# A change to a kernel

A Trainium2 kernel in raw Bass. Each change is traced through the code before it is run; then its result is given, and at the end why.

## The inputs

From the reference program:

~~~python
kernel_name = 'mk_conv_preact_d2_conv_nchw256_r2_909901'
_drawn_inputs = setup_inputs
def setup_inputs(seed: int=0):
    np.random.seed(seed)
    _w = jnp.asarray
    def _rec_inputs():
        import jax
        import jax.numpy as jnp
        _gk = jax.random.key(seed)
        x = -0.000125 + 0.9999 * jax.random.normal(jax.random.fold_in(_gk, 1), (2, 128, 128, 128), jnp.float32)
        return x
    x = _rec_inputs()
    def _L0_conv_setup():
        import jax, jax.numpy as jnp
        import numpy as np
        DIM = 128
        NUM_HEADS = 16
        WS = 8
        key = jax.random.key(seed)
        ks = jax.random.split(key, 6)
        B, C, H, W = (2, DIM, 128, 128)
        std = 1.0 / np.sqrt(C)
        x = jax.random.normal(ks[0], (B, C, H, W), dtype=jnp.float32)
        ac_w = jax.random.normal(ks[1], (C,), dtype=jnp.float32) * std
        ac_b = jax.random.normal(ks[2], (C,), dtype=jnp.float32) * 0.01
        qkv_w = jax.random.normal(ks[3], (3 * C, C), dtype=jnp.float32) * std
        proj_w = jax.random.normal(ks[4], (C, C), dtype=jnp.float32) * std
        proj_b = jax.random.normal(ks[5], (C,), dtype=jnp.float32) * 0.01
        return {'x': x, 'ac_w': ac_w, 'ac_b': ac_b, 'qkv_w': qkv_w, 'proj_w': proj_w, 'proj_b': proj_b}
    _L0_conv_all = _L0_conv_setup()
    _L0_conv_in = {k: v for k, v in _L0_conv_all.items() if k in ('ac_w', 'ac_b', 'qkv_w', 'proj_w', 'proj_b')}
    del _L0_conv_all
    def _L1_conv_setup():
        import jax, jax.numpy as jnp
        import numpy as np
        key = jax.random.key(seed)
        k1, k2, k3 = jax.random.split(key, 3)
        B, C, H, Wd = (16, 128, 56, 56)
        inp = jax.random.normal(k1, (B, C, H, Wd), dtype=jnp.float32)
        W = jax.random.normal(k2, (C, C, 3, 3), dtype=jnp.float32) / np.sqrt(C * 9)
        bias = jax.random.uniform(k3, (C, 1, 1), dtype=jnp.float32)
        return {'inp': inp, 'W': W, 'bias': bias}
    _L1_conv_all = _L1_conv_setup()
    _L1_conv_in = {k: v for k, v in _L1_conv_all.items() if k in ('W', 'bias')}
    del _L1_conv_all
    return {'x': x, 'L0_conv_ac_w': _L0_conv_in['ac_w'], 'L0_conv_ac_b': _L0_conv_in['ac_b'], 'L0_conv_qkv_w': _L0_conv_in['qkv_w'], 'L0_conv_proj_w': _L0_conv_in['proj_w'], 'L0_conv_proj_b': _L0_conv_in['proj_b'], 'L1_conv_W': _L1_conv_in['W'], 'L1_conv_bias': _L1_conv_in['bias']}
def setup_inputs(seed=0):
    import zlib
    import numpy as np
    out = dict(_drawn_inputs(seed))
    spreads = {}
    factors = {'L0_conv_ac_b': 40.345, 'L0_conv_proj_b': 5.661}
    for name, (base, spread) in spreads.items():
        noise = np.random.default_rng([zlib.crc32(name.encode()), seed]).standard_normal(out[name].shape)
        drawn = base * np.exp(spread * noise) if base else spread * noise
        out[name] = jnp.asarray(drawn.astype(out[name].dtype))
    for name, factor in factors.items():
        out[name] = (out[name] * factor).astype(out[name].dtype)
    return out
~~~

## The kernel

This version passes the check below. Parts that the changes do not touch are left out, as marked.

~~~python
from contextlib import ExitStack
import concourse.bass as bass
from concourse import mybir
F32 = mybir.dt.float32
F16 = mybir.dt.float16
ALU = mybir.AluOpType
ACT = mybir.ActivationFunctionType
AX = mybir.AxisListType
P = 128
BATCH = 2
C = 128
SIDE = 128
PIX = SIDE * SIDE
HEADS, HD, WS = 16, 8, 8
WIN = WS * WS
GROUPS, GC = 32, 4
EPS = 1e-5
UW = 8
UT = UW * WIN
UCOL = UW * WS
ACROSS = SIDE // UCOL
UNITS = PIX // UT
HR, HG, HJ = 2, 4, 2
PAIRS = UW // 2
EACH = UW // PAIRS
PARTS = 3
ROWS = HJ * HD * PARTS
HROWS = HD * PARTS
HP = HEADS // 2
VC = 4 * HD
HALF = 256
BUFS = 3
FIRST = 5
LAST = 3
G_MAX = 6.0
PAIR_MAX = 4096.0
QKV_SCALE = PAIR_MAX / (G_MAX * C)
CONV_SCALE = 256.0
TINY = 1e-12
CROWS = 8
CUNITS = SIDE // CROWS
XROWS = CROWS + 1
RING = 2 * CROWS + 2
OUTS = 3
WIDE = SIDE + 2
TAPS = 9
PLANES = 4
ROW_TAPS = 3
MATS = PLANES * ROW_TAPS
LOADS = 8
AHEAD = 8
def build(nc, x, ac_w, ac_b, qkv_w, proj_w, proj_b, conv_w, conv_b, out):
    stackd = nc.dram_tensor("stack_scratch", [BUFS, 2, P, PARTS, UT], F16, kind="Internal").ap()
    ctx = ExitStack()
    with ctx:
        def sb(name, shape, dt=F32):
            return ctx.enter_context(nc.sbuf_tensor(name, shape, dt))
        img = sb("img", [P, SIDE, SIDE])
        k_pl = sb("k_pl", [P, BUFS, HG, UT], F16)
        q_bd = sb("q_bd", [P, BUFS, HR, HG, HJ, UT], F16)
        v_ext = sb("v_ext", [P, BUFS, UW, HP // HJ, HJ + 1, VC // 2])
        g_both = sb("g_both", [P, BUFS * UT])
        g_hi, g_lo = (g_both[:, :].bitcast(F16)[:, k * BUFS * UT:(k + 1) * BUFS * UT].rearrange("p (s t) -> p s t", s=BUFS)
                      for k in range(2))
        w_hi = sb("w_hi", [P, 3, P], F16)
        w_lo = sb("w_lo", [P, 3, P], F16)
        pw = sb("pw", [P, P])
        c_hi = sb("c_hi", [P, MATS, P], F16)
        c_lo = sb("c_lo", [P, MATS, P], F16)
        adds = sb("adds", [P, HJ, VC])
        ident = sb("ident", [P, P])
        share = sb("share", [P, P])
        vecs = sb("vecs", [P, 4])
        st = sb("st", [P, UNITS, 6])
        sc = sb("sc", [P, 24])
        cf = sb("cf", [P, 12])
        am = sb("am", [P, 8])
        ws = sb("ws", [P, 8])
        m_all = sb("m_all", [P, 2, HEADS, PAIRS])
        m_pair = sb("m_pair", [PAIRS * HEADS, 2, P], F16)
        late_probs = sb("late_probs", [P, 2, 1024])
        work = sb("work", [P, 9984])
        def part(at, n):
            return work[:, at:at + n]
        aff = part(0, 512)
        gpre = part(512, 512)
        g32 = part(1024, 512)
        qk = part(1536, 1024).bitcast(F16).rearrange("p (s t) -> p s t", s=4)
        probs = [part(2560, 2 * 1024).rearrange("p (s t) -> p s t", s=2), late_probs]
        guess = [part(4608 + HALF * h, HALF) for h in range(2)]
        o_n = part(5120, 512)
        res = part(5632, 512)
        quot = [part(6420 + 2 * HALF * h, 2 * HALF) for h in range(2)]
        scaled = [quot[h][:, 0:HALF] for h in range(2)]
        near = [quot[h][:, HALF:2 * HALF] for h in range(2)]
        cx = g_both[:, 0:XROWS * WIDE].rearrange("p (r c) -> p r c", r=XROWS)
        plane = [part(i * XROWS * (SIDE // 2), XROWS * (SIDE // 2)).rearrange("p (r c) -> p r c", r=XROWS) for i in range(PLANES)]
        x_both = part(2304, PLANES * RING * (SIDE // 2)).bitcast(F16).rearrange("p (k i r c) -> p k i r c", k=2, i=PLANES, r=RING)
        x_hi, x_lo = x_both[:, 0, :, :, :], x_both[:, 1, :, :, :]
        c_out = [part(6912 + i * 1024, 1024).rearrange("p (r c) -> p r c", r=CROWS) for i in range(OUTS)]
        kept = [late_probs[:, e, :].rearrange("p (r c) -> p r c", r=CROWS) for e in range(2)]
        raw_qkv = part(0, 384).rearrange("p (t c) -> p t c", t=3)
        raw_proj = part(384, 128)
        raw_conv = part(640, C * TAPS).rearrange("p (i k) -> p i k", k=TAPS)
        mixed = part(1792, 2 * ROW_TAPS * C).rearrange("p (m k i) -> p m k i", m=2, k=ROW_TAPS)
        outer = part(2560, ROW_TAPS * C).rearrange("p (k i) -> p k i", k=ROW_TAPS)
        middle = part(2944, ROW_TAPS * C).rearrange("p (k i) -> p k i", k=ROW_TAPS)
        ones = work[0:2, 3328:3328 + P]
        ps = ctx.enter_context(nc.psum_tensor("ps", [P, 8, 512], F32))
        S_B, ST_B, PV_B, GA, GB = 0, 2, 4, 6, 7
        M_B = PV_B + 1
        NORM = 0
        names = {}
        def sem(name, per=1):
            s = ctx.enter_context(nc.semaphore(name))
            names[name] = (s, per)
            return s
# ... lines 118 to 123 left out
        q_sent = sem("q_sent", 32); k_sent = sem("k_sent", 32)
        q_in = sem("q_in", 64); k_in = sem("k_in", 32)
        s_done = sem("s_done", 4); max_done = sem("max_done", 4)
        mt_done = sem("mt_done"); m_hi_done = sem("m_hi_done"); m_lo_done = sem("m_lo_done")
# ... lines 128 to 138 left out
        w_in = sem("w_in"); x_in = [sem(f"x_in{i}") for i in range(LOADS)]; kept_done = sem("kept_done")
        pool_set = sem("pool_set"); pe_step = sem("pe_step"); act_step = sem("act_step")
        dve_step = sem("dve_step"); coef_ready = sem("coef_ready"); pads_zero = sem("pads_zero")
        aggr_done = sem("aggr_done"); gmean_done = sem("gmean_done"); dev_done = sem("dev_done")
        gvar_done = sem("gvar_done"); var_done = sem("var_done"); root_done = sem("root_done")
        amax_done = sem("amax_done"); diag_done = sem("diag_done"); scaled_done = sem("scaled_done")
        COUNTED = [n for n in names if n not in (
            "w_in kept_done pool_set pe_step act_step dve_step coef_ready pads_zero "
            "amax_done diag_done scaled_done aggr_done gmean_done dev_done gvar_done var_done root_done".split()) and not n.startswith("x_in")]
        def after(eng, s, unit, k=None):
            name = next(n for n, (h, _) in names.items() if h is s)
            per = names[name][1]
            eng.wait_ge(s, unit * per + (AHEAD * per + (per if k is None else k)))
        def pixels(u):
            return (u // ACROSS) * WS, (u % ACROSS) * UCOL
        block = ctx.enter_context(nc.Block())
        def iterations(b, one, late=None, at=0):
            for i in range(-FIRST, UNITS + LAST):
                if i == at and late:
                    late()
                one(i, i % BUFS, lambda lead: 0 <= i + lead < UNITS)
        def conv_units(one):
            for t in range(CUNITS):
                one(t, t == 0, t == CUNITS - 1)
        def carries(b, t):
            return b * (CUNITS // 2 - 1) + (t - 1) // 2
        def ring_rows(t):
            at = CROWS * (t % 2)
            return slice(at + (1 if t == 0 else 2), at + RING - CROWS)
        def new_rows(t):
            return slice(0 if t == 0 else 1, XROWS)
        def column(t, s):
            return cx[:, new_rows(t), s:s + SIDE - 1:2]
        def outputs(buf, s):
            return buf.rearrange("p r (c e) -> p (r c) e", e=2)[:, :, s]
        def halves(buf):
            return buf.rearrange("p r (c e) -> p e (r c)", e=2)
        def v_heads(c, e):
            return ps[64 * e:64 * e + 64, GA, :].rearrange("p (a c k j d) -> p a c k j d", a=PAIRS, c=2, j=HJ, d=HD)[:, :, c, :, :, :]
        def v_columns(c, e, buf):
            return v_ext[64 * c:64 * c + 64, buf, e:UW:2, :, 0:HJ + 1:HJ, HD * c:HD * c + HD]
        A_SLOPE, A_OFF, A_MEAN, C_SLOPE, C_OFF, C_MINUS = 0, 1, 2, 3, 4, 5
        S_QKV, S_CONV, R_QKV, R_CONV, R_EXP, R_RES, R_MINUS = 0, 1, 2, 3, 4, 5, 6
        @block.sync
        def _(sp):
            sp.dma_start(raw_qkv, qkv_w.rearrange("(t d) c -> d t c", t=3)).then_inc(w_in, 16)
            for c in range(2):
                sp.dma_start(raw_proj.rearrange("o (a j c d) -> o a j c d", j=HJ, c=2, d=HD)[:, :, :, c, :],
                             proj_w.rearrange("o (a c j d) -> o a c j d", c=2, j=HJ, d=HD)[:, :, c, :, :]).then_inc(w_in, 16)
            sp.dma_start(raw_conv, conv_w.rearrange("o i h w -> o i (h w)")).then_inc(w_in, 16)
            for i, v in enumerate((ac_w, ac_b, proj_b)):
                sp.dma_start(vecs[:, i:i + 1], v.rearrange("(c a) -> c a", a=1)).then_inc(w_in, 16)
            sp.dma_start(vecs[:, 3:4], conv_b.rearrange("c a b -> c (a b)")).then_inc(w_in, 16)
            rows = SIDE // LOADS
            for i in range(LOADS):
                sp.dma_start(img[:, rows * i:rows * i + rows, :], x[0, :, rows * i:rows * i + rows, :]).then_inc(x_in[i], 16)
            sp.wait_ge(pool_set, 9)
            for b in range(BATCH):
                def write(which, d, md, lo, sent):
                    after(sp, lo, d)
                    to = stackd[md, which]
                    sp.dma_start(to[:, 0:2, :], qk[:, 2 * which:2 * which + 2, :]).then_inc(sent, 16)
                    sp.dma_start(to[:, 2, :], qk[:, 1 + which, :]).then_inc(sent, 16)
                def queries_in(d, md):
                    after(sp, q_sent, d)
                    after(sp, st_done, d - BUFS)
                    after(sp, q_in, d - 1)
                    q_rows = stackd[md, 0].rearrange("(r g j d) s t -> r j (d s) g t", r=HR, g=HG, j=HJ)
                    for r in range(HR):
                        for j in range(HJ):
                            at = 64 * r + HROWS * j
                            sp.dma_start(q_bd[at:at + HROWS, md, r, :, j, :], q_rows[r, j]).then_inc(q_in, 16)
                def keys_in(d, md):
                    after(sp, k_sent, d)
                    after(sp, st_done, d - BUFS)
                    after(sp, k_in, d - 1)
                    k_rows = stackd[md, 1].rearrange("(r g a) s t -> r (a s) g t", r=HR, g=HG)
                    for r in range(HR):
                        sp.dma_start(k_pl[64 * r:64 * r + ROWS, md, :, :], k_rows[r]).then_inc(k_in, 16)
                def maxima(d, md):
                    after(sp, m_lo_done, d)
                    after(sp, st_done, d - BUFS)
                    for r in range(HR):
                        for k in range(2):
                            at = 64 * r + ROWS + k
                            sp.dma_start(q_bd[at:at + 1, md, r, :, :, :].rearrange("o g j (a t) -> o (g j a) t", a=PAIRS),
                                         m_pair[32 * r:32 * r + 32, k, :]).then_inc(m_in, 16)
                def one(i, m, live):
                    n = i + b * UNITS
                    if live(3):
                        queries_in(n + 3, (m + 3) % BUFS)
                        keys_in(n + 3, (m + 3) % BUFS)
                    if live(2):
                        maxima(n + 2, (m + 2) % BUFS)
                    if live(4):
                        after(sp, q_in, n + 1)
                        write(0, n + 4, (m + 4) % BUFS, q_lo_done, q_sent)
                        after(sp, k_in, n + 1)
                        write(1, n + 4, (m + 4) % BUFS, k_lo_done, k_sent)
                iterations(b, one)
                def refill(t, event):
                    sp.dma_start(img[:, t * CROWS:t * CROWS + CROWS, :],
                                 x[b + 1, :, t * CROWS:t * CROWS + CROWS, :]).then_inc(event, 16)
                def conv_one(t, top, bottom):
                    n = t + b * CUNITS
                    more = b + 1 < BATCH
                    if more and t == CUNITS - 4:
                        after(sp, cx_done, (b + 1) * CUNITS - 1)
                        sp.wait_ge(kept_done, 2)
                        for e in range(2):
                            refill(CUNITS - 2 + e, x_in[e])
                    after(sp, cadd_done, n)
                    after(sp, out_done, n - 1)
                    sp.dma_start(out[b, :, t * CROWS:t * CROWS + CROWS, :], c_out[n % OUTS][:, :, :]).then_inc(out_done, 16)
                    if more and t < CUNITS - 2:
                        after(sp, cx_done, n + 1)
                        after(sp, next_in, t - 1)
                        refill(t, next_in)
                conv_units(conv_one)
            after(sp, out_done, BATCH * CUNITS - 1)
        @block.gpsimd
        def _(pool):
            g = nc.gpsimd
            g.memset(ident[:, :], 0.0).then_inc(pool_set, 1)
            pool.wait_ge(pool_set, 1)
            g.memset(share[:, :], 1.0 / GC).then_inc(pool_set, 1)
            pool.wait_ge(pool_set, 2)
            g.memset(ones[:, :], 1.0).then_inc(pool_set, 1)
            pool.wait_ge(pool_set, 3)
            g.memset(m_all[:, 1, :, :], 0.0).then_inc(pool_set, 1)
            pool.wait_ge(pool_set, 4)
            g.affine_select(out=ident[:, :], in_=ident[:, :], compare_op=ALU.not_equal, fill=1.0,
                            base=0, pattern=[[-1, P]], channel_multiplier=1).then_inc(pool_set, 1)
            pool.wait_ge(pool_set, 5)
            sv = share[:, :].rearrange("p (a c) -> p a c", c=GC)
            g.affine_select(out=sv, in_=sv, compare_op=ALU.is_ge, fill=0.0,
                            base=0, pattern=[[-GC, GROUPS], [0, GC]], channel_multiplier=1).then_inc(pool_set, 1)
            pool.wait_ge(pool_set, 6)
            g.affine_select(out=sv, in_=sv, compare_op=ALU.is_ge, fill=0.0,
                            base=GC - 1, pattern=[[GC, GROUPS], [0, GC]], channel_multiplier=-1).then_inc(pool_set, 1)
            pool.wait_ge(pool_set, 7)
            g.memset(q_bd[:, :, :, :, :, :].bitcast(F32), 0.0).then_inc(pool_set, 1)
            pool.wait_ge(pool_set, 8)
            g.memset(k_pl[:, :, :, :], -PAIR_MAX).then_inc(pool_set, 1)
            pool.wait_ge(pool_set, 9)
            g.memset(v_ext[:, :, :, :, :, :], 0.0).then_inc(pool_set, 1)
            pool.wait_ge(pool_set, 10)
            g.memset(adds[:, :, :], 0.0).then_inc(pool_set, 1)
            pool.wait_ge(pool_set, 11)
            for j in range(HJ):
                for c in range(2):
                    at = 2 * HD * j + HD * c
                    g.memset(adds[64 * c:64 * c + 64, j, at:at + HD], 1.0).then_inc(pool_set, 1)
                    pool.wait_ge(pool_set, 12 + 2 * j + c)
            for b in range(BATCH):
                def quotient(d, h):
                    after(pool, quot_out, d, h + 1)
                    after(pool, proj_done, d - 1)
                    g.tensor_scalar(near[h], near[h], -2.0, None, ALU.add).then_inc(less_done, 1)
                    after(pool, less_done, d, h + 1)
                    g.tensor_tensor(o_n[:, HALF * h:HALF * h + HALF], near[h], scaled[h], ALU.mult).then_inc(o_done, 1)
                def one(i, m, live):
                    n = i + b * UNITS
                    if live(-2):
                        quotient(n - 2, 1)
                    if live(3):
                        after(pool, g_hi_done, n + 3)
                        g.tensor_tensor(g_lo[:, (m + 3) % BUFS, :], g32, g_hi[:, (m + 3) % BUFS, :], ALU.subtract).then_inc(g_lo_done, 1)
                    if live(-3):
                        row, col = pixels(i - 3)
                        here = img[:, bass.ds(row, WS), bass.ds(col, UCOL)]
                        after(pool, res_done, n - 3)
                        g.tensor_tensor(here, here, res.rearrange("p (r c) -> p r c", r=WS), ALU.add).then_inc(x1_done, 1)
                    if live(-1):
                        quotient(n - 1, 0)
                def last_unit():
                    residual(CUNITS - 1, b * CUNITS - 1, True)
                iterations(b, one, late=last_unit if b else None, at=-FIRST)
                def residual(t, n, spared):
                    c = outputs_view(n)
                    x1 = (kept[t - CUNITS + 2] if spared and t >= CUNITS - 2 else img[:, t * CROWS:t * CROWS + CROWS, :])
                    x1 = x1.rearrange("p r (c e) -> p (r c) e", e=2)
                    after(pool, sums_out, n)
                    if t < CUNITS - 4:
                        after(pool, planes_done, n + 3, 2)
                    g.tensor_tensor(c[:, :, 0], c[:, :, 0], x1[:, :, 0], ALU.add).then_inc(cadd_done, 1)
                    if t < CUNITS - 4:
                        after(pool, planes_done, n + 3, 4)
                    g.tensor_tensor(c[:, :, 1], x1[:, :, 1], c[:, :, 1], ALU.subtract).then_inc(cadd_done, 1)
                def outputs_view(n):
                    return c_out[n % OUTS].rearrange("p r (c e) -> p (r c) e", e=2)
                def conv_one(t, top, bottom):
                    n = t + b * CUNITS
                    more = b + 1 < BATCH
                    if more and top:
                        after(pool, x1_done, (b + 1) * UNITS - 1)
                        for e in range(2):
                            r0 = (CUNITS - 2 + e) * CROWS
                            g.tensor_copy(kept[e], img[:, r0:r0 + CROWS, :]).then_inc(kept_done, 1)
                        pool.wait_ge(kept_done, 2)
                    if not bottom or not more:
                        residual(t, n, more)
                conv_units(conv_one)
        @block.scalar
        def _(act):
            a = nc.scalar
            for n in COUNTED:
                s, per = names[n]
                act.sem_inc(s, AHEAD * per)
            def root(k):
                act.wait_ge(var_done, k + 1)
                a.activation(sc[:, 5:6], sc[:, 4:5], ACT.Sqrt).then_inc(root_done, 1)
            act.wait_ge(pe_step, 3)
            a.copy(w_hi[:, :, :], ps[:, 0, 0:3 * P].rearrange("p (t d) -> p t d", t=3)).then_inc(act_step, 1)
            act.wait_ge(pe_step, 4)
            a.copy(pw[:, :], ps[:, 1, 0:P]).then_inc(act_step, 1)
            for j in range(MATS // 4):
                act.wait_ge(pe_step, 5 + j)
                a.copy(c_hi[:, 4 * j:4 * j + 4, :], ps[:, 2 + j, :].rearrange("p (t d) -> p t d", d=P)).then_inc(act_step, 1)
            for b in range(BATCH):
                root(2 * b)
                act.preload_act_table_set("natural_log_exp_and_others")
                def exps(d, p):
                    h = p // 2
                    after(act, st_done, d, p + 1)
                    after(act, pv_done, d - 1, 2 * h + 2)
                    a.activation(probs[h][:, p % 2, :], ps[:, ST_B:ST_B + 2, :].rearrange("p w t -> p (w t)"), ACT.Exp,
                                 scale=ws[:, R_EXP:R_EXP + 1]).then_inc(exp_done, 1)
                def guesses(d, h):
                    after(act, pv_done, d, 2 * h + 2)
                    after(act, quot_out, d - 1, h + 1)
                    a.activation(guess[h], ps[:, PV_B + h, HALF:2 * HALF], ACT.Ln).then_inc(ln_done, 1)
                    after(act, ln_done, d, h + 1)
                    a.activation(guess[h], guess[h], ACT.Exp, scale=-1.0).then_inc(guess_done, 1)
                def one(i, m, live):
                    n = i + b * UNITS
                    if live(-1):
                        exps(n - 1, 3)
                    if live(4):
                        after(act, g32_done, n + 4)
                        after(act, v_done, n + 4 - BUFS)
                        a.copy(g_hi[:, (m + 4) % BUFS, :], g32).then_inc(g_hi_done, 1)
                    if live(-2):
                        after(act, proj_done, n - 2)
                        after(act, x1_done, n - 3)
                        a.activation(res.rearrange("p (y n x) -> p n y x", y=WS, n=UW),
                                     ps[:, GB, :].rearrange("p (n y x) -> p n y x", y=WS, n=UW), ACT.Identity,
                                     scale=ws[:, R_RES:R_RES + 1], bias=vecs[:, 2:3]).then_inc(res_done, 1)
                    if live(-1):
                        guesses(n - 1, 1)
                    if live(0):
                        exps(n, 0)
                    if live(2):
                        if b == 0 and i + 2 == 0:
                            act.wait_ge(pool_set, 10)
                        after(act, v_done, n + 2)
                        after(act, pv_done, n + 2 - BUFS)
                        for c, e in ((0, 0), (0, 1), (1, 0), (1, 1)):
                            a.copy(v_columns(c, e, (m + 2) % BUFS), v_heads(c, e)).then_inc(v_out, 1)
                    if live(0):
                        exps(n, 1)
                    if live(3):
                        after(act, k_done, n + 3)
                        after(act, k_sent, n + 2)
                        a.copy(qk[:, 2, :], ps[:, GB, :]).then_inc(k_hi_done, 1)
                    if live(1):
                        after(act, mt_done, n + 1)
                        after(act, m_in, n)
                        a.mul(m_pair[:, 0, :], ps[0:PAIRS * HEADS, M_B, 0:P], 1.0 / PAIR_MAX).then_inc(m_hi_done, 1)
                    if live(3):
                        after(act, q_done, n + 3)
                        after(act, q_sent, n + 2)
                        a.copy(qk[:, 1, :], ps[:, GA, :]).then_inc(q_hi_done, 1)
                    if live(0):
                        exps(n, 2)
                        guesses(n, 0)
                iterations(b, one, late=(lambda: bases(b * CUNITS - 1)) if b else None, at=-FIRST)
                root(2 * b + 1)
                def bases(n):
                    after(act, conv_done, n, 2)
                    after(act, out_done, n - OUTS)
                    for e, (col, bias) in enumerate(((R_CONV, vecs[:, 3:4]), (R_MINUS, cf[:, C_MINUS:C_MINUS + 1]))):
                        a.activation(outputs(c_out[n % OUTS], e), ps[:, PLANES * (n % 2) + 1, :], ACT.Identity,
                                     scale=ws[:, col:col + 1], bias=bias).then_inc(base_out, 1)
                def conv_one(t, top, bottom):
                    n = t + b * CUNITS
                    def normed(t, n):
                        after(act, planes_done, n - 1)
                        last = XROWS - (1 if t == CUNITS - 1 else 0)
                        r = slice(new_rows(t).start, last)
                        a.activation(cx[:, r, 1:1 + SIDE], img[:, t * CROWS + r.start:t * CROWS + r.stop, :],
                                     ACT.Identity, scale=cf[:, C_SLOPE:C_SLOPE + 1], bias=cf[:, C_OFF:C_OFF + 1]).then_inc(cx_done, 1)
                    def high(i, t, n):
                        after(act, planes_done, n, i + 1)
                        if t % 2 == 0:
                            after(act, conv_done, n - 1, i + 1)
                        elif t > 1:
                            after(act, carried, carries(b, t - 2))
                        a.copy(x_hi[:, i, ring_rows(t), :], plane[i][:, new_rows(t), :]).then_inc(x_hi_done, 1)
# ... lines 438 to 454 left out
        def _(dve):
            v = nc.vector
            chain = [0]
            def link(ins):
                chain[0] += 1
                ins.then_inc(dve_step, 1)
                dve.wait_ge(dve_step, chain[0])
            dve.wait_ge(w_in, 16 * 8)
            v.tensor_reduce(am[:, 0:1], raw_qkv, AX.XY, ALU.max, apply_absolute_value=True).then_inc(amax_done, 1)
            v.tensor_reduce(am[:, 1:2], raw_conv, AX.XY, ALU.max, apply_absolute_value=True).then_inc(amax_done, 1)
            dve.wait_ge(pe_step, 1)
            link(v.tensor_reduce(am[0:2, 2:3], ps[0:2, 0, 0:P], AX.X, ALU.max))
            dve.wait_ge(pool_set, 5)
            v.tensor_scalar(am[0:2, 4:6], ident[0:2, 0:2], am[0:2, 2:3], None, ALU.mult).then_inc(diag_done, 1)
            dve.wait_ge(pe_step, 2)
# ... lines 470 to 487 left out
            for i in range(UNITS):
# ... lines 489 to 497 left out
                dve.wait_ge(x_in[i * LOADS // UNITS], 16)
                stats = v.bn_stats(st[:, i, :], flat[:, i * UT:(i + 1) * UT])
            link(stats)
            def norm(k):
# ... lines 502 to 520 left out
            for b in range(BATCH):
# ... lines 522 to 529 left out
                def scale(d, h):
                    after(dve, guess_done, d, h + 1)
                    after(dve, o_done, d - 1, h + 1)
                    v.tensor_tensor(quot[h].rearrange("p (s t) -> p s t", s=2), ps[:, PV_B + h, :].rearrange("p (s t) -> p s t", s=2),
                                    guess[h].unsqueeze(1).broadcast_to([P, 2, HALF]), ALU.mult).then_inc(quot_out, 1)
                def row_max(d, p):
                    after(dve, s_done, d, p + 1)
                    if p == 0:
                        after(dve, mt_done, d - 1)
                    v.tensor_reduce(m_all[:, 0, :, p],
                                    ps[:, S_B:S_B + 2, :].rearrange("p r (a k) -> p (r a) k", k=WIN), AX.X,
                                    ALU.max).then_inc(max_done, 1)
                def one(i, m, live):
                    n = i + b * UNITS
                    if live(5):
                        row, col = pixels(i + 5)
                        if b and i + 5 == 0:
                            after(dve, x_lo_done, b * CUNITS - 1)
                        after(dve, gpre_done, n + 4)
                        v.tensor_scalar(aff.rearrange("p (r c) -> p r c", r=WS), img[:, bass.ds(row, WS), bass.ds(col, UCOL)],
                                        cf[:, A_SLOPE:A_SLOPE + 1], cf[:, A_OFF:A_OFF + 1], ALU.mult, ALU.add).then_inc(aff_done, 1)
                    if live(1):
                        row_max(n + 1, 2)
                    if live(-1):
                        scale(n - 1, 1)
                    if live(1):
                        row_max(n + 1, 3)
                    if live(5):
                        row, col = pixels(i + 5)
                        after(dve, aff_done, n + 5)
                        after(dve, g32_done, n + 4)
                        v.scalar_tensor_tensor(out=gpre.rearrange("p (r c) -> p r c", r=WS),
                                               in0=img[:, bass.ds(row, WS), bass.ds(col, UCOL)],
                                               scalar=cf[:, A_MEAN:A_MEAN + 1],
                                               in1=aff.rearrange("p (r c) -> p r c", r=WS),
                                               op0=ALU.subtract, op1=ALU.mult).then_inc(gpre_done, 1)
                    if live(1):
                        after(dve, m_hi_done, n + 1)
                        v.scalar_tensor_tensor(out=m_pair[:, 1, :], in0=ps[0:PAIRS * HEADS, M_B, 0:P], scalar=1.0 / PAIR_MAX,
                                               in1=m_pair[:, 0, :], op0=ALU.mult, op1=ALU.subtract).then_inc(m_lo_done, 1)
                    if live(3):
                        after(dve, q_hi_done, n + 3)
                        v.tensor_tensor(qk[:, 0, :], ps[:, GA, :], qk[:, 1, :], ALU.subtract).then_inc(q_lo_done, 1)
                        after(dve, k_hi_done, n + 3)
                        v.tensor_tensor(qk[:, 3, :], ps[:, GB, :], qk[:, 2, :], ALU.subtract).then_inc(k_lo_done, 1)
                    if live(2):
                        row_max(n + 2, 0)
                    if live(-3):
                        row, col = pixels(i - 3)
                        after(dve, x1_done, n - 3)
                        v.bn_stats(st[:, i - 3, :],
                                   img[:, bass.ds(row, WS), bass.ds(col, UCOL)]).then_inc(bn_done, 1)
                    if live(5):
                        after(dve, gpre_done, n + 5)
                        after(dve, g_lo_done, n + 4)
                        v.tensor_scalar(g32.rearrange("p (n y x) -> p y n x", n=UW, y=WS),
                                        gpre.rearrange("p (y n x) -> p y n x", n=UW, y=WS),
                                        0.0, G_MAX, ALU.max, ALU.min).then_inc(g32_done, 1)
                    if live(0):
                        if b and i == 0:
                            after(dve, out_done, b * CUNITS - 1)
                        scale(n, 0)
                    if live(2):
                        row_max(n + 2, 1)
                iterations(b, one, late=(lambda: sums(b * CUNITS - 1)) if b else None, at=-FIRST)
                after(dve, bn_done, (b + 1) * UNITS - 1)
                gm, r, t0, t1 = norm(2 * b + 1)
# ... lines 597 to 605 left out
                def ends(n):
                    bank = PLANES * (n % 2)
                    after(dve, base_out, n)
                    after(dve, conv_done, n)
                    c = halves(c_out[n % OUTS])
                    v.scalar_tensor_tensor(out=c, in0=ps[:, bank:bank + PLANES:PLANES - 1, :], scalar=ws[:, R_CONV:R_CONV + 1], in1=c,
                                           op0=ALU.mult, op1=ALU.add).then_inc(ends_out, 1)
                def middle_sums(n):
                    after(dve, ends_out, n)
                    c = halves(c_out[n % OUTS])
                    v.scalar_tensor_tensor(out=c, in0=ps[:, PLANES * (n % 2) + 2, :].unsqueeze(1).broadcast_to([P, 2, 512]),
                                           scalar=ws[:, R_CONV:R_CONV + 1], in1=c, op0=ALU.mult, op1=ALU.add).then_inc(sums_out, 1)
                def sums(n):
                    ends(n)
                    middle_sums(n)
                def conv_one(t, top, bottom):
                    n = t + b * CUNITS
                    def plane_of(i, t, n):
                        after(dve, cx_done, n)
                        after(dve, x_lo_done, n - 1, i + 1)
                        if t == CUNITS - 1 and i == 0:
                            after(dve, planes_done, n - 1)
                            v.memset(cx[:, XROWS - 1, 1:1 + SIDE], 0.0).then_inc(pads_zero, 1)
                            dve.wait_ge(pads_zero, 4 * b + 4)
                        l, r, op = ((0, 2, ALU.subtract), (1, 2, ALU.add), (2, 1, ALU.subtract), (1, 3, ALU.subtract))[i]
                        v.tensor_tensor(plane[i][:, new_rows(t), :], column(t, l), column(t, r), op).then_inc(planes_done, 1)
                    def low(i, t, n):
                        after(dve, x_hi_done, n, i + 1)
                        v.tensor_tensor(x_lo[:, i, ring_rows(t), :], plane[i][:, new_rows(t), :], x_hi[:, i, ring_rows(t), :],
                                        ALU.subtract).then_inc(x_lo_done, 1)
                    def carry(n):
                        after(dve, conv_done, n - 1)
                        after(dve, x_lo_done, n)
                        flat = x_both.rearrange("p k i r c -> p (k i) (r c)")
                        w = SIDE // 2
                        v.tensor_copy(flat[:, :, 0:2 * w], flat[:, :, (RING - 2) * w:RING * w]).then_inc(carried, 1)
# ... lines 642 to 671 left out
                def strip_stats(s):
                    if isinstance(s, int) and s >= CUNITS - 2:
                        dve.wait_ge(x_in[s - (CUNITS - 2)], 32)
                    else:
                        after(dve, next_in, s)
                    for half in range(2):
                        stats = v.bn_stats(st[:, bass.ds(s * 2 + half, 1), :].rearrange("p a s -> p (a s)"),
                                          img[:, bass.ds(s * CROWS + half * 4, 4), :])
                    stats.then_inc(nbn_done, 1)
                conv_units(conv_one)
                if b + 1 < BATCH:
                    after(dve, nbn_done, CUNITS - 1)
        @block.tensor
        def _(pe):
            t_ = nc.tensor
            pe.wait_ge(pool_set, 7)
            pe.wait_ge(amax_done, 2)
            t_.transpose(ps[0:2, 0, 0:P], am[:, 0:2], ident[:, :]).then_inc(pe_step, 1)
            pe.wait_ge(diag_done, 1)
            t_.matmul(ps[:, 0, 0:2], ones[:, :], am[0:2, 4:6], start=True, stop=True).then_inc(pe_step, 1)
            pe.wait_ge(scaled_done, 1)
            for k in range(3):
                mm = t_.transpose(ps[:, 0, k * P:(k + 1) * P], raw_qkv[:, k, :], ident[:, :])
            mm.then_inc(pe_step, 1)
            mm = t_.transpose(ps[:, 1, 0:P], raw_proj, ident[:, :])
            mm.then_inc(pe_step, 1)
            pe.wait_ge(scaled_done, 2)
            for q in range(MATS):
                i, k = divmod(q, ROW_TAPS)
                src = mixed[:, i - 1, k, :] if i in (1, 2) else raw_conv[:, :, 3 * k + (0 if i == 0 else 2)]
                mm = t_.transpose(ps[:, 2 + q // 4, (q % 4) * P:(q % 4 + 1) * P], src, ident[:, :])
                if q % 4 == 3:
                    mm.then_inc(pe_step, 1)
            def norm_mean(k):
                pe.wait_ge(aggr_done, k + 1)
                t_.matmul(ps[:, NORM, 0:1], share[:, :], sc[:, 0:1], start=True, stop=True).then_inc(gmean_done, 1)
            def norm_variance(k):
                pe.wait_ge(dev_done, k + 1)
                t_.matmul(ps[:, NORM, 1:2], share[:, :], sc[:, 3:4], start=True, stop=True).then_inc(gvar_done, 1)
            def three(o, lhs_hi, lhs_lo, rhs_hi, rhs_lo, first=True, last=True):
                t_.matmul(o, lhs_hi, rhs_hi, start=first, stop=False)
                t_.matmul(o, lhs_lo, rhs_hi, start=False, stop=False)
                return t_.matmul(o, lhs_hi, rhs_lo, start=False, stop=last)
            norm_mean(0)
            norm_variance(0)
            for b in range(BATCH):
                def project(which, bank, md, event):
                    three(ps[:, bank, :], w_hi[:, which, :], w_lo[:, which, :],
                          g_hi[:, md, :], g_lo[:, md, :]).then_inc(event, 1)
                def v_rows(md):
                    r_hi, r_lo = (r[:, 2, :].rearrange("p (k c x) -> p c k x", c=2, x=HJ * HD) for r in (w_hi, w_lo))
                    for a in range(PAIRS):
                        tok = slice(a * P, a * P + P)
                        l_hi, l_lo = g_hi[:, md, tok], g_lo[:, md, tok]
                        for k, (lhs, rhs) in enumerate(((l_hi, r_hi), (l_lo, r_hi), (l_hi, r_lo))):
                            mm = t_.matmul(ps[:, GA, tok], lhs, rhs, start=(k == 0), stop=(k == 2))
                    mm.then_inc(v_done, 1)
                def scores(d, md, p):
                    after(pe, max_done, d, p)
                    for g in range(HG):
                        for j in range(HJ):
                            for w in range(EACH):
                                tok = slice((EACH * p + w) * WIN, (EACH * p + w + 1) * WIN)
                                at = g * P + j * WIN
                                for r in range(HR):
                                    rows = slice(64 * r, 64 * r + ROWS)
                                    mm = t_.matmul(ps[64 * w:64 * w + 64, S_B + r, at:at + WIN],
                                                   q_bd[rows, md, r, g, j, tok], k_pl[rows, md, g, tok],
                                                   start=True, stop=True)
                    mm.then_inc(s_done, 1)
                def scores_t(d, md, p):
                    after(pe, exp_done, d, p)
                    for w in range(EACH):
                        tok = slice((EACH * p + w) * WIN, (EACH * p + w + 1) * WIN)
                        for g in range(HG):
                            a, c = g // 2, g % 2
                            mm = t_.matmul(ps[64 * c:64 * c + 64, ST_B + w, a * 256:a * 256 + 256],
                                           k_pl[:, md, g, tok], q_bd[:, md, :, g, :, tok],
                                           start=True, stop=True)
                    mm.then_inc(st_done, 1)
                def weigh(d, md, p):
                    h = p // 2
                    after(pe, exp_done, d, p + 1)
                    if p == 0:
                        after(pe, v_out, d)
                    if p % 2 == 0:
                        after(pe, quot_out, d - 1, h + 1)
                    strips = [(2 * r + a, P * r + 256 * a) for r in range(HR) for a in range(2)]
                    for w in range(EACH):
                        at = (p % 2) * P + w * WIN
                        for j in range(HJ):
                            for k, col in strips:
                                col += 512 * w + WIN * j
                                mm = t_.matmul(ps[32 * k:32 * k + 32, PV_B + h, at:at + WIN],
                                               v_ext[:, md, EACH * p + w, k, j:j + 2, :].rearrange("p s y -> p (s y)"),
                                               probs[h][:, p % 2, col:col + WIN],
                                               start=(j == 0), stop=(j == HJ - 1))
                    if p % 2:
                        for j in range(HJ):
                            for k, col in strips:
                                col += WIN * j
                                mm = t_.matmul(ps[32 * k:32 * k + 32, PV_B + h, HALF:2 * HALF], adds[:, j, :], sums_of(h, col),
                                               start=(j == 0), stop=(j == HJ - 1))
                    mm.then_inc(pv_done, 1)
                def sums_of(h, col):
                    return probs[h].rearrange("p s (w x) -> p (s w) x", w=EACH)[:, :, col:col + WIN]
                def one(i, m, live):
                    n = i + b * UNITS
                    if i == -FIRST and b:
                        after(pe, sums_out, b * CUNITS - 1)
                    if live(-1):
                        weigh(n - 1, (m - 1) % BUFS, 3)
                    if live(0):
                        after(pe, m_in, n)
                        scores_t(n, m, 0)
                    if live(1):
                        scores(n + 1, (m + 1) % BUFS, 2)
                    if live(2):
                        if live(2):
                            after(pe, q_lo_done, n + 2)
                        else:
                            after(pe, v_out, n + 1)
                        v_rows((m + 2) % BUFS)
                    if live(3):
                        if live(-2):
                            after(pe, res_done, n - 2)
                        else:
                            after(pe, k_lo_done, n + 2)
                        after(pe, g_lo_done, n + 3)
                        project(1, GB, (m + 3) % BUFS, k_done)
                    if live(1):
                        scores(n + 1, (m + 1) % BUFS, 3)
                    if live(0):
                        scores_t(n, m, 1)
                        weigh(n, m, 0)
                    if live(3):
                        if live(2):
                            after(pe, v_out, n + 2)
                        else:
                            after(pe, q_lo_done, n + 2)
                        project(0, GA, (m + 3) % BUFS, q_done)
                    if live(1):
                        if live(-1):
                            after(pe, quot_out, n - 1)
                        else:
                            after(pe, m_lo_done, n)
                        after(pe, max_done, n + 1)
                        t_.transpose(ps[:, M_B, 0:P], m_all[:, :, :, :].rearrange("p e h a -> p (e h a)"),
                                     ident[:, :]).then_inc(mt_done, 1)
                    if live(0):
                        scores_t(n, m, 2)
                        weigh(n, m, 1)
                    if live(2):
                        after(pe, q_in, n + 2)
                        after(pe, k_in, n + 2)
                        scores(n + 2, (m + 2) % BUFS, 0)
                    if live(0):
                        scores_t(n, m, 3)
# ... lines 830 to 832 left out
                    if live(-1):
# ... lines 834 to 837 left out
                        after(pe, o_done, n - 1)
                        t_.matmul(ps[:, GB, :], pw[:, :], o_n, start=True, stop=True).then_inc(proj_done, 1)
                    if live(2):
                        scores(n + 2, (m + 2) % BUFS, 1)
                iterations(b, one)
                norm_mean(2 * b + 1)
                norm_variance(2 * b + 1)
                def conv_one(t, top, bottom):
                    n = t + b * CUNITS
                    for i in range(PLANES):
# ... lines 848 to 852 left out
                        for k in range(ROW_TAPS):
                            q = i * ROW_TAPS + k
                            rows = slice(CROWS * (t % 2) + k, CROWS * (t % 2) + k + CROWS)
                            mm = three(ps[:, bank, :], c_hi[:, q, :], c_lo[:, q, :], x_hi[:, i, rows, :], x_lo[:, i, rows, :],
                                       first=(k == 0), last=(k == ROW_TAPS - 1))
                        mm.then_inc(conv_done, 1)
                    if bottom and b + 1 < BATCH:
                        after(pe, sums_out, n - 1)
# ... lines 861 to 863 left out
_INS = ["x", "L0_conv_ac_w", "L0_conv_ac_b", "L0_conv_qkv_w", "L0_conv_proj_w", "L0_conv_proj_b",
        "L1_conv_W", "L1_conv_bias"]
_OUT = ((2, 128, 128, 128), "float32")
def kernel(**inputs):
# ... lines 868 to 873 left out
    for name in _INS:
        a = _np.ascontiguousarray(inputs[name])
        arrays[f"in_{name}_dram"] = a
        args.append(nc.dram_tensor(f"in_{name}_dram", a.shape, _mybir.dt.from_np(a.dtype), kind="ExternalInput").ap())
    shape, dtype = _OUT
    args.append(nc.dram_tensor("out_0_dram", shape, _mybir.dt.from_np(_np.dtype(dtype)), kind="ExternalOutput").ap())
# ... lines 880 to 883 left out
~~~

## The check

Each version is built for the chip and then run in the instruction-level simulator with its race detector on. The run must end, and the outputs must be finite and agree with the reference within bounds. A version can fail by a data race, a semaphore race, a deadlock, NaN or inf, wrong values, a read of memory that it has not written, or a refusal by the build. The simulator fills memory that was never written with NaN and refuses most reads of bytes that still belong to an earlier tile.

## Change 1, to the kernel above

~~~diff
--- before.py
+++ after.py
@@ -57,7 +57,7 @@
             return ctx.enter_context(nc.sbuf_tensor(name, shape, dt))
         img = sb("img", [P, SIDE, SIDE])
         k_pl = sb("k_pl", [P, BUFS, HG, UT], F16)
-        q_bd = sb("q_bd", [P, BUFS, HR, HG, HJ, UT], F16)
+        q_bd = sb("q_bd", [P, BUFS, HG, HJ, UT], F16)
         v_ext = sb("v_ext", [P, BUFS, UW, HP // HJ, HJ + 1, VC // 2])
         g_both = sb("g_both", [P, BUFS * UT])
         g_hi, g_lo = (g_both[:, :].bitcast(F16)[:, k * BUFS * UT:(k + 1) * BUFS * UT].rearrange("p (s t) -> p s t", s=BUFS)
@@ -207,7 +207,7 @@
                     for r in range(HR):
                         for j in range(HJ):
                             at = 64 * r + HROWS * j
-                            sp.dma_start(q_bd[at:at + HROWS, md, r, :, j, :], q_rows[r, j]).then_inc(q_in, 16)
+                            sp.dma_start(q_bd[at:at + HROWS, md, :, j, :], q_rows[r, j]).then_inc(q_in, 16)
                 def keys_in(d, md):
                     after(sp, k_sent, d)
                     after(sp, st_done, d - BUFS)
@@ -221,7 +221,7 @@
                     for r in range(HR):
                         for k in range(2):
                             at = 64 * r + ROWS + k
-                            sp.dma_start(q_bd[at:at + 1, md, r, :, :, :].rearrange("o g j (a t) -> o (g j a) t", a=PAIRS),
+                            sp.dma_start(q_bd[at:at + 1, md, :, :, :].rearrange("o g j (a t) -> o (g j a) t", a=PAIRS),
                                          m_pair[32 * r:32 * r + 32, k, :]).then_inc(m_in, 16)
                 def one(i, m, live):
                     n = i + b * UNITS
@@ -277,7 +277,7 @@
             g.affine_select(out=sv, in_=sv, compare_op=ALU.is_ge, fill=0.0,
                             base=GC - 1, pattern=[[GC, GROUPS], [0, GC]], channel_multiplier=-1).then_inc(pool_set, 1)
             pool.wait_ge(pool_set, 7)
-            g.memset(q_bd[:, :, :, :, :, :].bitcast(F32), 0.0).then_inc(pool_set, 1)
+            g.memset(q_bd[:, :, :, :, :].bitcast(F32), 0.0).then_inc(pool_set, 1)
             pool.wait_ge(pool_set, 8)
             g.memset(k_pl[:, :, :, :], -PAIR_MAX).then_inc(pool_set, 1)
             pool.wait_ge(pool_set, 9)
@@ -736,18 +736,21 @@
                                 for r in range(HR):
                                     rows = slice(64 * r, 64 * r + ROWS)
                                     mm = t_.matmul(ps[64 * w:64 * w + 64, S_B + r, at:at + WIN],
-                                                   q_bd[rows, md, r, g, j, tok], k_pl[rows, md, g, tok],
+                                                   q_bd[rows, md, g, j, tok], k_pl[rows, md, g, tok],
                                                    start=True, stop=True)
                     mm.then_inc(s_done, 1)
                 def scores_t(d, md, p):
                     after(pe, exp_done, d, p)
                     for w in range(EACH):
                         tok = slice((EACH * p + w) * WIN, (EACH * p + w + 1) * WIN)
-                        for g in range(HG):
-                            a, c = g // 2, g % 2
-                            mm = t_.matmul(ps[64 * c:64 * c + 64, ST_B + w, a * 256:a * 256 + 256],
-                                           k_pl[:, md, g, tok], q_bd[:, md, :, g, :, tok],
-                                           start=True, stop=True)
+                        for a in range(HG // 2):
+                            for r in range(HR):
+                                rows = slice(64 * r, 64 * r + ROWS + 2)
+                                for c in range(2):
+                                    g, at = 2 * a + c, a * 256 + r * 128
+                                    mm = t_.matmul(ps[64 * c:64 * c + 64, ST_B + w, at:at + 128],
+                                                   k_pl[rows, md, g, tok], q_bd[rows, md, g, :, tok],
+                                                   start=True, stop=True)
                     mm.then_inc(st_done, 1)
                 def weigh(d, md, p):
                     h = p // 2
~~~

### Trace

1. The diff, hunk by hunk.
   - Hunk 1: `q_bd` loses its HR axis, from [P, 3, 2, 4, 2, 512] F16 to [P, 3, 4, 2, 512] F16.
   - Hunk 2: `queries_in` DMAs write `q_bd[at:at + HROWS, md, :, j, :]`; semaphore `q_in`.
   - Hunk 3: `maxima` DMAs write `q_bd[at:at + 1, md, :, :, :]`; semaphore `m_in`.
   - Hunk 4: the Pool memset of `q_bd` loses one index; `pool_set` goes 7 to 8 as before.
   - Hunk 5: `scores` reads `q_bd[rows, md, g, j, tok]`, writing banks S_B + r (0, 1). `scores_t` splits each K=128, N=256 matmul into two of K=50, N=128 over r, writing bank ST_B + w (2, 3); semaphore `st_done`.

2. Space. `q_bd` held 3·2·4·2·512·2 = 49152 bytes per partition and now holds 24576. It only shrinks, so no space question arises.

3. Do the writers still fit their destinations? For r=0, j=0: at=0, rows 0..23. For r=0, j=1: rows 24..47. For r=1, j=0: rows 64..87. For r=1, j=1: rows 88..111. The destination is [24, 4, 512], and `q_rows[r, j]` is (d s)=24, g=4, t=512. The shapes agree. The four DMAs hit disjoint (partition, j) regions, so dropping the r axis makes no two of them overlap, and the count of 64 per unit on `q_in` is unchanged.

4. `maxima`: at = 48, 49, 112, 113. The destination is [1, 4, 2, 512] viewed as `o (g j a) t` = [1, 32, 128]. The g stride is 1024 and the j stride 512, with a at 128, so the merge is regular. The source `m_pair[32 * r:32 * r + 32, k, :]` is 32 × 128. Same count, disjoint rows from `queries_in`. This closes.

5. Is every byte written before it is read? The memset covers the whole of `q_bd`: each partition has 12288 F16 values, an even number for the F32 bitcast. SP issues no `queries_in` before `sp.wait_ge(pool_set, 9)`, and that follows the eighth increment, which is the `q_bd` memset. `scores` reads rows 0..47 and 64..111 after `q_in` and `k_in`. `scores_t` additionally reads rows 48, 49, 112, 113 after `after(pe, m_in, n)`. For `k_pl`, rows 48, 49, 112, 113 hold the memset value -PAIR_MAX, since `keys_in` writes only `64 * r:64 * r + ROWS`. Nothing unwritten is read.

6. Is the arithmetic the same? Before, slot r of `q_bd` was nonzero only on rows 64r..64r+49, and the other rows contributed zero. Now K runs over exactly those rows, `slice(64 * r, 64 * r + ROWS + 2)`, being 0..49 and 64..113. Rows 50..63 had zero q. The dropped products were all zero, so each sum is kept.

7. Output columns. Before, columns a·256.. ran (r, j, token), meaning r·128 + j·64 + t. Now `at = a * 256 + r * 128` and the moving operand `q_bd[rows, md, g, :, tok]` is [50, 2, 64], 128 columns. g = 2a + c matches `a, c = g // 2, g % 2`. For g=3: a=1, c=1, partitions 64..127, columns 256..383 (r=0) and 384..511 (r=1). `weigh` reads `P * r + 256 * a` plus 512w plus 64j, which lands correctly. All 512 columns on both halves are written, so the exps read no stale bytes. The stationary is [50, 64], giving 64 output partitions.

8. Waits across engines. `scores_t(d, md, p)` starts after `exp_done` (d, p), and ACT reads banks 2, 3 only after `st_done` at p + 1. The last matmul carries the increment. The Trainium skill's tensor-engine page states that matmuls start and complete in program order, concurrent tiles included, so one increment on the last is sound. The `q_bd` reuse waits `after(sp, st_done, d - BUFS)` still cover every reader: `scores` of that unit precedes its last `scores_t` on PE. These close.

9. `start=True` on each matmul clears bits over bank × quadrants. Four matmuls write each half of one bank, at different columns, and none accumulates onto an earlier one. The bits cause no wrong value.

10. Do the PE instructions collide among themselves? Before, every `scores_t` matmul had K=128: all row groups, one row tile, with column halves 0 or 64. Now K=50 starting at partition 0 or 64, so the row tile is row position 0 or 64 and the column tile is 64c. For p=0, w=0, a=0, md=0 the sequence is:
   - r=0, c=0: tile (0, 0), bank 2, partitions 0..63, columns 0..127.
   - r=0, c=1: tile (0, 64), bank 2, partitions 64..127, columns 0..127.
   - r=1, c=0: tile (64, 0), bank 2, partitions 0..63, columns 128..255.
   - r=1, c=1: tile (64, 64), bank 2, partitions 64..127, columns 128..255.
   - a=1 repeats with columns 256 and up, still bank 2.

   The first and third use different row tiles and write one bank and the same quadrants 0 and 1. Nothing but queue order stands between them; the only wait in the function is `after(pe, exp_done, d, p)` at the top, and `then_inc` is only on the final matmul. The Trainium skill's PSUM page says that different row tiles may not access the same PSUM bank at the same time and that software must synchronise them; two such TensorE writes into one bank × quadrant were measured to raise the collision error at four or more columns. Here there are 128 columns.

11. Does program order rescue it? Matmuls in disjoint tiles overlap, with starts only about 4 ns apart, while a 128-column stream takes tens of ns. So (0, 0) is still writing when (64, 0) begins. The interposed (0, 64) occupies another column tile and shares the row group with (0, 0), which delays the third by at most a stream plus drain; in-order completion does not separate the write windows. The transition from a=0, r=1, c=1 to a=1, r=0, c=0 and then c=1 repeats the conflict with even fewer instructions between: tile (64, 64) and tile (0, 64) write bank 2, quadrants 2 and 3.

12. Contrast with `scores`. It row-tiles too, yet writes `S_B + r`: row tile 0 goes to bank 0 and row tile 64 to bank 1, so no bank is shared between row tiles. `weigh` contracts all 128 partitions, with `v_ext` zero-padded, into one bank. `scores_t` is now the only place among the printed lines where two row tiles share a bank.

13. Neighbours: `scores_t(n, m, 0)` is preceded by `weigh` into bank 5, and `scores` writes to banks 0 and 1. Neither shares banks 2 or 3 with it. The left-out lines of `one` and `conv_one` are not needed for this.

14. Weighing. Values, shapes, initialisation, semaphore counts and space all hold. The one fault is the unordered pair of TensorE writes from row tiles 0 and 64 into bank ST_B + w, on the same quadrants, met at the first `scores_t` of unit 0 and on every later one. If the check models it, it is reported as a PSUM bank conflict. The remaining doubt is whether the race detector treats same-queue matmuls of different row tiles as unordered; otherwise the version computes correct values. The forecast is a data race.

Verdict before the run: it fails with a data race (chance of passing: 22 in 100).

### Result

The version failed with a data race.

~~~text
PsumBankConflict: PSUM bank conflict (core 0): PE WRITE(ps) and the earlier PE WRITE(ps) both use PSUM bank 2, partitions 0-31, and nothing orders them: the earlier instruction is PE instruction #256 and engine PE is only synchronized with PE instructions through #223. PSUM collision: two Tensor Engine matmuls from different row tiles (stationary operands at SBUF partitions 0 and 64, tiling mode 64x64) write the same PSUM bank quadrant (partitions 0-63 and 0-63) without ordering. The PE array runs different row tiles of one tiling mode concurrently; on trn2 this is NRT error 1004 (PSUM_COLLISION) at 4 or more fp32 columns per matmul and silently wrong sums at 1-2 columns.
Prior Instruction I-9788 :  PE Matmult wait:S[exp_done]>=32 out=[dt.float32@ps_set+1024:[[4096, 64], [1, 128]]] in=[dt.float16@q_bd_set:[[12288, 50], [512, 2], [1, 64]], dt.float16@k_pl_set:[[6144, 50], [1, 64]]] start_tensor_calc=True stop_tensor_calc=True tile_size=(64, 64) tile_position=(0, 0) 
Current Instruction I-9790 :  PE Matmult out=[dt.float32@ps_set+1152:[[4096, 64], [1, 128]]] in=[dt.float16@q_bd_set+786432:[[12288, 50], [512, 2], [1, 64]], dt.float16@k_pl_set+393216:[[6144, 50], [1, 64]]] start_tensor_calc=True stop_tensor_calc=True tile_size=(64, 64) tile_position=(64, 0) 
~~~

## Trying a fix

Step 10 found this fault: the prior matmul I-9788 at tile_position (0, 0) and current I-9790 at (64, 0) write `ps_set+1024` and `+1152`, both bank 2. The repair must give each row tile its own bank, as `scores` does, while `exps` restores the order that `weigh` reads.

~~~diff
--- before.py
+++ after.py
@@ -363,5 +363,6 @@
                     after(act, st_done, d, p + 1)
                     after(act, pv_done, d - 1, 2 * h + 2)
-                    a.activation(probs[h][:, p % 2, :], ps[:, ST_B:ST_B + 2, :].rearrange("p w t -> p (w t)"), ACT.Exp,
+                    a.activation(probs[h][:, p % 2, :].rearrange("p (q r y) -> p r q y", q=4, r=HR),
+                                 ps[:, ST_B:ST_B + 2, :].rearrange("p r (q y) -> p r q y", q=4), ACT.Exp,
                                  scale=ws[:, R_EXP:R_EXP + 1]).then_inc(exp_done, 1)
                 def guesses(d, h):
@@ -748,6 +749,6 @@
                                 rows = slice(64 * r, 64 * r + ROWS + 2)
                                 for c in range(2):
-                                    g, at = 2 * a + c, a * 256 + r * 128
-                                    mm = t_.matmul(ps[64 * c:64 * c + 64, ST_B + w, at:at + 128],
+                                    g, at = 2 * a + c, (2 * w + a) * P
+                                    mm = t_.matmul(ps[64 * c:64 * c + 64, ST_B + r, at:at + P],
                                                    k_pl[rows, md, g, tok], q_bd[rows, md, g, :, tok],
                                                    start=True, stop=True)
~~~

Row tile 0 now writes only bank 2 and row tile 64 only bank 3; different column tiles may share a bank. Each bank receives four blocks of 128 columns, 512 in all. With q = 2w + a, the exps write 256q + 128r = 512w + 256a + 128r, exactly where `weigh` and `sums_of` read. Counts and space stay. The remaining risk is the activation's three free dimensions, though `v_columns` already uses more, so a pass is likely. Chance of passing: 90 in 100.

The patched version passed the check.

The run confirms that one bank per row tile satisfies the check and that the reordered write in `exps` keeps the values within bounds; the patched version was not run on a chip. The patch cures the fault without an added wait, and keeps the smaller `q_bd` and the K=50 matmuls. It gives up only the old rule of one bank per `w`. The layout could perhaps instead be followed in `weigh` and `sums_of`, which was not tried. The word "must" before the patch is too strict: a semaphore wait that orders the writes of the two row tiles would also meet the rule.

## Why change 1 failed

The deciding rule is in the Trainium skill's PSUM page: matmuls from different row tiles of one tiling mode may not write one bank × quadrant unless software orders them, whichever columns they use. Before the change K=128 used every row group, so `scores_t` had only one row tile and queue order was enough.

A chip would be harmed too: the page measured error 1004 at four or more fp32 columns, and here there are 128. This kernel was not run on a chip.

The trace in hindsight. The forecast was right, and step 10 decided it. Step 11 is false in "with even fewer instructions between": tiles (64, 64) and (0, 64) are the fourth and sixth matmuls, with one between, the same as between the first and third. Step 11 also guessed a delay of "at most a stream plus drain"; no page or message bounds it so. Step 12's contrast with `scores`, which uses bank `S_B + r`, holds and is the pattern that the patched version adopts. The result settles step 14's doubt: the checker does treat same-queue matmuls of different row tiles as unordered.

To carry over. When a full-height matmul is split into matmuls whose operands start at different SBUF partitions (here 0 and 64), check that each row tile writes its own PSUM bank, or that a wait or an explicit drain orders the writes of different row tiles of one tiling mode into one bank × quadrant; separate columns and queue order do not protect a shared bank × quadrant.
